# A change to a kernel

A Trainium2 kernel in raw Bass. Each change is traced through the code before it is run; then its result is given, and at the end why.

## The inputs

The reference program's inputs, by name, type and shape:

~~~text
x: float32 [4, 1024, 512]
ctx_1024: float32 [4, 64, 512]
mask_BxSxS2_bk0: bool [4, 1024, 64]
L0_attn_in_proj_w: float32 [2048, 512]
L0_attn_conv_w: float32 [1024, 128, 4]
L0_attn_conv_b: float32 [1024]
L0_attn_ln_g: float32 [1024]
L0_attn_ln_b: float32 [1024]
L0_attn_fc_w: float32 [512, 1024]
L0_attn_fc_b: float32 [512]
L0_attn_cproj_w: float32 [1024, 512]
L0_attn_cproj_b: float32 [1024]
L0_attn_out_w: float32 [512, 1024]
L0_xattn_Wq: float32 [512, 512]
L0_xattn_bq: float32 [512]
L0_xattn_Wk: float32 [512, 512]
L0_xattn_bk: float32 [512]
L0_xattn_Wv: float32 [512, 512]
L0_xattn_bv: float32 [512]
L0_xattn_Wo: float32 [512, 512]
L0_xattn_bo: float32 [512]
L0_ffn_Wg: float32 [512, 8]
L0_ffn_We: float32 [512, 512]
L0_ffn_be: float32 [512]
~~~

## The kernel

This version passes the check below. Parts that the changes do not touch are left out, as marked.

~~~python
from contextlib import ExitStack
import concourse.bass as bass
from concourse import mybir
ALU = mybir.AluOpType
ACT = mybir.ActivationFunctionType
AX = mybir.AxisListType
F32 = mybir.dt.float32
F16 = mybir.dt.float16
BF16 = mybir.dt.bfloat16
P = 128
B, S, D = 4, 1024, 512
I = 1024
MID = 512
TAPS, GROUPS = 4, 8
KEYS, HEADS = 64, 8
E = 8
CAP = B * S // E
EPS = 1e-5
TILE = 512
SUBS = TILE // P
HALVES = S // TILE
# ... lines 22 to 28 stand in the diff
BIG = 1e30
W_SCALE = 2.0 ** 8
LN_SCALE = 2.0 ** 8
P_SCALE = 2.0 ** 6
H_SCALE = 2.0 ** 7
MID_SCALE = 2.0 ** 6
W2_SCALE = H_SCALE * W_SCALE / MID_SCALE
# ... lines 36 to 40 left out
def at_least(eng, sem, value):
    if isinstance(value, int) and value <= 0:
        return
    eng.wait_ge(sem, value)
def product3(pe, out, chunks, start=True, stop=True):
    last = len(chunks) - 1
    for n, (l_hi, l_lo, r_hi, r_lo) in enumerate(chunks):
        pe.matmul(out, l_hi, r_hi, start=start and n == 0, stop=False)
        pe.matmul(out, l_hi, r_lo, start=False, stop=False)
        mm = pe.matmul(out, l_lo, r_hi, start=False, stop=stop and n == last)
    return mm
# ... lines 52 to 54 left out
):
    x_v = x.rearrange("b (h s p) d -> b h p s d", h=HALVES, p=P)
    x1_dram = nc.dram_tensor("x1_scratch", (B * HALVES, P, SUBS, D), F32).ap()
    out_v = out.rearrange("b (s p) d -> (b s) p d", p=P)
    m_dram = nc.dram_tensor("m_scratch", (B, P, 2, KD, HEADS * KEYS), F16).ap()
    vw_dram = nc.dram_tensor("vw_scratch", (B, P, 2, PAIRS, D), F16).ap()
    top = ExitStack()
    with top:
        def sem(name):
            return top.enter_context(nc.semaphore(name))
        def sb_in(stack):
            return lambda name, shape, dt=F32: stack.enter_context(nc.sbuf_tensor(name, shape, dt))
        bank = [top.enter_context(nc.psum_tensor(f"bank{n}", [P, 512], F32)) for n in range(8)]
# ... lines 68 to 77 left out
        xs = sb("xs", [P, HALVES, SUBS, D])
        xn = sb("xn", [P, SUBS, D])
# ... lines 80 to 83 left out
        in_w = sb("in_w", [P, 2, KD, 2 * I], F16)
        conv_fc_w = sb("conv_fc_w", [P, 2 * GROUPS * TAPS * P + 2 * KI * MID], F16)
        conv_w = conv_fc_w[:, 0:2 * GROUPS * TAPS * P].rearrange("p (t g k o) -> p t g k o", t=2, g=GROUPS, k=TAPS)
        fc_w = conv_fc_w[:, 2 * GROUPS * TAPS * P:].rearrange("p (t k n) -> p t k n", t=2, k=KI)
        m_w = in_w[:, :, :, :].rearrange("p t k n -> p (t k n)").rearrange(
            "p (b t k n) -> p b t k n", b=B, t=2, k=KD)
        vw_w = conv_fc_w[:, :].rearrange("p (b t k n) -> p b t k n", b=B, t=2, k=PAIRS)
        mid_stack = ExitStack()
        mb = sb_in(mid_stack)
        out_w = mb("out_w", [P, 2, KI, D], F16)
        w2 = mb("w2", [P, 2, KD, D], F16)
        fc_g_row = mb("fc_g_row", [P, MID])
# ... lines 96 to 101 stand in the diff
        bn_done, mv_done, va_done, rs_done = sem("bn_done"), sem("mv_done"), sem("va_done"), sem("rs_done")
        nm_done, nb_done = sem("nm_done"), sem("nb_done")
        xn_done = sem("xn_done")
        resid_done = sem("resid_done")
# ... lines 106 to 111 stand in the diff
        h_hi, h_lo, h_sq, h_sum, q_sum = sem("h_hi"), sem("h_lo"), sem("h_sq"), sem("h_sum"), sem("q_sum")
        stats_done = sem("stats_done")
        ln2_mneg, ln2_e2, ln2_msq, ln2_v, ln2_r = (sem("ln2_mneg"), sem("ln2_e2"), sem("ln2_msq"),
                                                   sem("ln2_v"), sem("ln2_r"))
        fc_done, t_done, u_done, silu_done = sem("fc_done"), sem("t_done"), sem("u_done"), sem("silu_done")
# ... lines 117 to 124 stand in the diff
            pe.wait_ge(xn_done, SUBS * t + s + 1)
            at_least(pe, xt_lo, SUBS * t + s)
            for k in range(KD):
                tr = pe.transpose(XT_B[:, k * P:(k + 1) * P], xn[:, s, k * P:(k + 1) * P], ident[:, :])
            tr.then_inc(xt_tr, 1)
        def xt_hi_part(act, t, s):
            act.wait_ge(xt_tr, SUBS * t + s + 1)
            at_least(act, ipg, GROUPS * t)
            act.activation(xT[:, 0, :, s * P:(s + 1) * P],
                           XT_B[:, :].rearrange("p (k n) -> p k n", k=KD), ACT.Copy)\
               .then_inc(xt_hi, 1)
        def normalise_x(act, t, half, s):
# ... lines 137 to 139 left out
            act.activation(xn[:, s, :], xs[:, half, s, :], ACT.Identity, bias=nb[:, s:s + 1],
                           scale=rs[:, s:s + 1]).then_inc(xn_done, 1)
# ... lines 142 to 145 left out
        def ln_var(dve, t):
            carry(dve, pad_dve[:, :], (bn_done, SUBS * t + SUBS), (xn_done, SUBS * t))
            for s in range(SUBS):
                ins = dve.bn_aggr(mv[:, s, :], bn[:, s, :])
# ... lines 150 to 154 left out
        def xt_lo_part(dve, t, s):
            dve.wait_ge(xt_hi, SUBS * t + s + 1)
            r = slice(s * P, (s + 1) * P)
            dve.tensor_tensor(xT[:, 1, :, r], XT_B[:, :].rearrange("p (k n) -> p k n", k=KD),
                              xT[:, 0, :, r], ALU.subtract).then_inc(xt_lo, 1)
# ... lines 160 to 165 left out
        def residual(pool, t, half):
            for s in range(SUBS):
                pool.wait_ge(xn_done, SUBS * t + s + 1)
                pool.tensor_tensor(xs[:, half, s, :], xs[:, half, s, :], out_b_row[:, :], ALU.add)\
# ... lines 170 to 198 stand in the diff
        p_job = sem("p_job")
        p_hi = sem("p_hi")
        p_evac = sem("p_evac")
# ... lines 202 to 207 stand in the diff
        K_JOB, V_JOB, HB_JOB, M_JOB = 0, KD, 2 * KD, 2 * KD + PAIRS
        VW_JOB = M_JOB + KD * PAIRS
        FC_B_JOB, FC_G_JOB, OUT_B_JOB = [VW_JOB + B * PAIRS + n for n in range(3)]
        W2_JOB = OUT_B_JOB + 1
        JOBS = W2_JOB + KD
        def job_bank(n):
# ... lines 214 to 225 stand in the diff
                return hi, lo, raw_conv[:, q * 2048:(q + 1) * 2048], W_SCALE
            if n < IN_PIECE:
                q = n - OUT_PIECE
# ... lines 229 to 235 stand in the diff
        def vw_out(n):
            return vw_stage[:, n % VW_SLOTS, :, :]
        def prep_over(eng):
            eng.wait_ge(p_evac, JOBS)
            eng.wait_ge(p_wlo, PIECES)
        def prep_sp(sp):
# ... lines 242 to 249 stand in the diff
                sp.dma_start(vec[:, 4 * KI + n * KD:4 * KI + (n + 1) * KD], v).then_inc(landed["small"], 16)
            sp.dma_start(ident[:, :], ident_in).then_inc(landed["small"], 16)
            sp.dma_start(tri_f, tri_in).then_inc(landed["small"], 16)
            sp.dma_start(prio[:, :], prio_in).then_inc(landed["small"], 16)
            sp.dma_start(masku[:, :, :], mask).then_inc(landed["small"], 16)
            sp.dma_start(fc_b_row[:, :], fc_b.partition_broadcast(P)).then_inc(landed["small"], 16)
# ... lines 256 to 262 stand in the diff
                sp.wait_ge(p_evac, M_JOB + PAIRS * (m + 1))
                for b in range(B):
                    sp.dma_start(m_dram[b, :, :, m, :], m_stage[m % 2][:, b, :, :]).then_inc(m_stored[m % 2], 16)
            out_raw = out_wT.rearrange(kn, p=P)
            for n in range(B * PAIRS):
                sp.wait_ge(p_evac, VW_JOB + n + 1)
                sp.dma_start(vw_dram[n // PAIRS, :, :, n % PAIRS, :], vw_out(n)).then_inc(vw_stored[n % VW_SLOTS], 16)
# ... lines 270 to 272 left out
                if n in (1, 7):
                    q = slice(0, KI // 2) if n == 1 else slice(KI // 2, KI)
                    sp.dma_start(raw_out[:, q, :], out_raw[:, q, :]).then_inc(landed["outw"], 16)
            sp.dma_start(xs[:, 0, :, :], x_v[0, 0]).then_inc(x_landed[0], 16)
# ... lines 277 to 287 stand in the diff
            pool.memset(vbd, 0.0).then_inc(p_const, 1)
            pool.memset(ones_b[:, :], 1.0).then_inc(p_const, 1)
# ... lines 290 to 295 stand in the diff
            def slot(n):
                at_least(pe, p_evac, n - 7)
# ... lines 298 to 305 stand in the diff
                    if k == KD - 1:
                        mm.then_inc(p_job, 1)
            pe.wait_ge(landed["wv"], 16)
            for m in range(KD):
                o = slot(V_JOB + m)[:, 0:B * KEYS]
                for k in range(KD):
                    mm = pe.matmul(o, wv_r[:, k, m * P:(m + 1) * P], ctx[:, k, :], start=(k == 0), stop=(k == KD - 1))
                mm.then_inc(p_job, 1)
            pe.wait_ge(p_evac, K_JOB + KD)
            for c in range(PAIRS):
                o = slot(HB_JOB + c)
                pe.matmul(o[:, :], bqv[:, c:c + 1].to_broadcast([P, P]), kbd[:, c, :, :].rearrange("p b n -> p (b n)"),
                          start=True, stop=True).then_inc(p_job, 1)
            pe.wait_ge(landed["wq"], 16)
            for m in range(KD):
                for c in range(PAIRS):
                    o = slot(M_JOB + PAIRS * m + c)
                    pe.matmul(o[:, :], wq_r[:, c, m * P:(m + 1) * P], kbd[:, c, :, :].rearrange("p b n -> p (b n)"),
                              start=True, stop=True).then_inc(p_job, 1)
            pe.wait_ge(landed["wo"], 16)
            pe.wait_ge(p_evac, V_JOB + KD)
            for b in range(B):
# ... lines 328 to 337 stand in the diff
            pe.wait_ge(p_wlo, FC_PIECE + FC_N)
            o = slot(FC_G_JOB)
            for k in range(KI):
                for q in range(2):
                    mm = pe.matmul(o[:, :], ones16[:, :], fc_w[:, q, k, :], start=(k + q == 0),
                                   stop=(k == KI - 1 and q == 1))
            mm.then_inc(p_job, 1)
            pe.wait_ge(p_vec, 5)
            pe.wait_ge(p_wlo, OUT_PIECE + OUT_N)
            product3(pe, slot(OUT_B_JOB)[:, :],
# ... lines 348 to 351 left out
            for m in range(KD):
                o = slot(W2_JOB + m)
                for k in range(KI):
                    if m == KD - 1 and k == KI // 2:
                        transpose_x(pe, 0, 2)
                    mm = pe.matmul(o[:, :], raw_cproj[:, k, m * P:(m + 1) * P], raw_out[:, k, :],
                                   start=(k == 0), stop=(k == KI - 1))
                mm.then_inc(p_job, 1)
# ... lines 360 to 364 left out
            transpose_x(pe, 0, 3)
            pe.wait_ge(p_whi, PIECES)
            pe.wait_ge(p_wlo, PIECES)
# ... lines 368 to 373 stand in the diff
                    n = PAIRS * m + c
                    act.wait_ge(p_job, M_JOB + n + 1)
                    if m < 2:
                        act.wait_ge(p_evac, V_JOB + KD)
                    else:
                        act.wait_ge(m_stored[m % 2], 16 * B)
# ... lines 380 to 386 stand in the diff
            for n in range(B * PAIRS):
                act.wait_ge(p_job, VW_JOB + n + 1)
                if n >= VW_SLOTS:
                    act.wait_ge(vw_stored[n % VW_SLOTS], 16 * (n // VW_SLOTS))
                act.activation(vw_out(n)[:, 0, :], job_bank(VW_JOB + n)[:, :],
                               ACT.Copy, scale=W_SCALE).then_inc(p_hi, 1)
                if n == 0:
# ... lines 394 to 403 stand in the diff
                act.wait_ge(vw_stored[n], 16 * B * PAIRS // VW_SLOTS)
            for m in range(KD):
# ... lines 406 to 419 stand in the diff
        def prep_dve(dve):
            def split(n):
                hi, lo, raw, scale = piece(n)
                dve.wait_ge(p_whi, n + 1)
                dve.scalar_tensor_tensor(lo, raw, scale, hi, ALU.mult, ALU.subtract).then_inc(p_wlo, 1)
            dve.memset(ones1[:, :], 1.0).then_inc(p_vec, 1)
            dve.wait_ge(landed["small"], 16 * SMALL)
            dve.tensor_scalar(g256[:, :], ln_gv, W_SCALE, None, ALU.mult).then_inc(p_vec, 1)
            dve.tensor_scalar(conv_bs[:, :], conv_bv, P_SCALE * W_SCALE, None, ALU.mult).then_inc(p_vec, 1)
            dve.tensor_copy(tri[:, :], tri_f).then_inc(p_vec, 1)
            for job, bd, bias, scale, const in ((K_JOB, kbd, bkv, 0.125 * W_SCALE, 1), (V_JOB, vbd, bvv, 1.0, 2)):
                dve.wait_ge(p_const, const)
                for m in range(KD):
                    dve.wait_ge(p_job, job + m + 1)
                    for q in range(2):
                        r = slice(64 * q, 64 * q + 64)
                        ins = dve.tensor_scalar(
# ... lines 437 to 439 left out
            for c in range(PAIRS):
                dve.wait_ge(p_job, HB_JOB + c + 1)
                dve.tensor_scalar(hbias[:, :, c * P:(c + 1) * P],
                                  job_bank(HB_JOB + c)[:, :].rearrange("p (b n) -> p b n", b=B),
                                  1.0 / W_SCALE, None, ALU.mult).then_inc(p_evac, 1)
            for m in range(KD):
                for c in range(PAIRS):
                    n = PAIRS * m + c
                    dve.wait_ge(p_hi, n + 1)
                    dve.tensor_tensor(m_out(n)[:, :, 1, :], job_bank(M_JOB + n)[:, :].rearrange("p (b n) -> p b n", b=B),
                                      m_out(n)[:, :, 0, :], ALU.subtract).then_inc(p_evac, 1)
                for k in (2 * m, 2 * m + 1):
                    split(FC_PIECE + k)
            for n in range(B * PAIRS):
# ... lines 454 to 460 stand in the diff
               .then_inc(p_vec, 1)
            for n in range(OUT_N):
                split(OUT_PIECE + n)
            dve.wait_ge(p_job, FC_B_JOB + 1)
            dve.tensor_tensor(fc_b_row[:, :], job_bank(FC_B_JOB)[:, :], fc_b_row[:, :], ALU.add).then_inc(p_evac, 1)
            dve.wait_ge(p_job, FC_G_JOB + 1)
            dve.tensor_scalar(fc_g_row[:, :], job_bank(FC_G_JOB)[:, :], H_SCALE, None, ALU.mult).then_inc(p_evac, 1)
# ... lines 468 to 473 left out
            for m in range(KD):
                if m >= 2:
                    xt_lo_part(dve, 0, m - 2)
                if m == KD - 1:
                    split(IN_PIECE + 2)
                    split(IN_PIECE + 3)
                    xt_lo_part(dve, 0, 2)
                dve.wait_ge(p_hi, (KD + B) * PAIRS + m + 1)
                dve.scalar_tensor_tensor(w2[:, 1, m, :], job_bank(W2_JOB + m)[:, :], W2_SCALE,
                                         w2[:, 0, m, :], ALU.mult, ALU.subtract).then_inc(p_evac, 1)
                if m == 1:
                    split(IN_PIECE)
                    split(IN_PIECE + 1)
            xt_lo_part(dve, 0, 3)
# ... lines 488 to 495 stand in the diff
        hsum = ab("hsum", [P, TILE])
        qsum = ab("qsum", [P, TILE])
        hT = ab("hT", [P, 2, KI, TILE], F16)
        mneg = ab("mneg", [P, SUBS])
        msq = ab("msq", [P, SUBS])
        e2 = ab("e2", [P, SUBS])
# ... lines 502 to 516 stand in the diff
            with sp.Fori(1, B - 1) as b:
                for half in range(HALVES):
                    tile(b, half, x_v[b + 1, half])
            tile(B - 1, 0, x1_dram[0])
            sp.wait_ge(ipg, TILES * GROUPS)
            sp.dma_start(m_w[:, 0], m_dram[0]).then_inc(m_landed[0], 16)
            sp.wait_ge(conv_done, TILES * GROUPS)
# ... lines 524 to 532 stand in the diff
                o = bank[1 if gate_half else 0]
                if g == 0:
                    at_least(pe, t_done, SUBS * t)
                    if not gate_half:
                        pe.wait_ge(xt_lo, SUBS * t + SUBS)
                elif gate_half:
# ... lines 539 to 562 stand in the diff
                    pe.wait_ge(h_done, GROUPS * t + GROUPS - 3 + s)
                r = slice(s * P, (s + 1) * P)
                for g in range(KI):
                    if s == 0:
                        pe.wait_ge(h_lo, GROUPS * t + g + 1)
                    mm = product3(pe, bank[s][:, :], [(hT[:, 0, g, r], hT[:, 1, g, r],
                                                       fc_w[:, 0, g, :], fc_w[:, 1, g, :])],
                                  start=(g == 0), stop=(g == KI - 1))
                mm.then_inc(fc_done, 1)
            def stats(t):
                pe.wait_ge(h_sum, GROUPS * t + GROUPS)
                pe.wait_ge(q_sum, GROUPS * t + GROUPS)
                for n, v in enumerate((hsum, qsum)):
                    for s in range(SUBS):
                        c = n * SUBS + s
                        mm = pe.matmul(ST_B[:, c:c + 1], v[:, s * P:(s + 1) * P], ones1[:, :],
                                       start=True, stop=True)
                mm.then_inc(stats_done, 1)
            def out_h(t, s):
# ... lines 582 to 586 left out
                mm = product3(pe, bank[OUT_BANK[s]][:, :],
# ... lines 588 to 639 left out
        def a_act(act):
            def mt_hi_part(t, s):
                act.wait_ge(mt_tr, SUBS * t + s + 1)
                at_least(act, out_done, SUBS * t + max(s - 1, 0))
                act.activation(mT[:, s % 2, 0, :, :], MT_B[:, :].rearrange("p (k n) -> p k n", k=KD),
                               ACT.Copy, scale=MID_SCALE).then_inc(mt_hi, 1)
# ... lines 646 to 652 stand in the diff
                    if g < GROUPS:
# ... lines 654 to 667 stand in the diff
                        act.activation(hT[:, 0, q, :], hh[:, q % 2, :], ACT.Copy,
                                       scale=H_SCALE / (P_SCALE * W_SCALE)).then_inc(h_hi, 1)
                        at_least(act, q_sum, GROUPS * t + max(q - 1, 0))
                        act.activation(sq[:, q % 2, :], hh[:, q % 2, :], ACT.Square,
                                       scale=1.0 / (P_SCALE * W_SCALE)).then_inc(h_sq, 1)
# ... lines 673 to 694 left out
        def a_dve(dve):
            def p_part(t, half, g):
                n = GROUPS * t + g + 1
# ... lines 698 to 723 stand in the diff
                                         hT[:, 0, g, :], ALU.mult, ALU.subtract).then_inc(h_lo, 1)
            def ln2_stats(t):
                dve.wait_ge(stats_done, t + 1)
                dve.tensor_scalar(mneg[:, :], ST_B[:, 0:SUBS], -1.0 / (P_SCALE * W_SCALE * I), None, ALU.mult)\
                   .then_inc(ln2_mneg, 1)
                dve.tensor_scalar(e2[:, :], ST_B[:, SUBS:2 * SUBS], FC_SQ / I, EPS * FC_SQ, ALU.mult, ALU.add)\
# ... lines 730 to 734 left out
                dve.wait_ge(ln2_e2, t + 1)
                dve.tensor_tensor(v2[:, :], e2[:, :], msq[:, :], ALU.subtract).then_inc(ln2_v, 1)
# ... lines 737 to 749 stand in the diff
                dve.scalar_tensor_tensor(mT[:, s % 2, 1, :, :], MT_B[:, :].rearrange("p (k n) -> p k n", k=KD),
                                         MID_SCALE, mT[:, s % 2, 0, :, :], ALU.mult, ALU.subtract)\
                   .then_inc(mt_lo, 1)
            def x1_part(t, half, s):
# ... lines 754 to 767 stand in the diff
                        ln_var(dve, t + 1)
                    if g >= 1:
# ... lines 770 to 848 left out
        bias = cb_("bias", [P, 2, HEADS, KEYS])
# ... lines 850 to 855 left out
        e8, den, rden = cb_("e8", [P, E]), cb_("den", [P, 1]), cb_("rden", [P, 1])
        kv, kept, gk, gf = cb_("kv", [P, E]), cb_("kept", [P, 1]), cb_("gk", [P, 1]), cb_("gf", [P, 1])
# ... lines 858 to 875 left out
                                                          sem("sub_done"), sem("ex_done"))
        su_done, ri_done, rw_done, pr_done, bo_done = (sem("su_done"), sem("ri_done"), sem("rw_done"),
# ... lines 878 to 887 stand in the diff
            return not isinstance(j, int) or 0 <= j < NSUB
        AHEAD = SUBS
# ... lines 890 to 902 left out
        def b_sp(sp):
            kn = "(k p) n -> p k n"
# ... lines 905 to 907 left out
            def step(b, k, j):
# ... lines 909 to 921 left out
        def b_pe(pe):
# ... lines 923 to 931 left out
            def step(b, k, j):
# ... lines 933 to 966 left out
                if real(w):
# ... lines 968 to 972 left out
                    at_least(pe, den_done, w)
                    product3(pe, R_B[:, 0:E], pairs(x3, wg_w, KD)).then_inc(r_done, 1)
                    at_least(pe, y_done, w)
                    product3(pe, WE_B[:, :], pairs(x3, we_w, KD)).then_inc(we_done, 1)
                    pe.wait_ge(oh_done, w + 1)
                    at_least(pe, kept_done, w)
                    pe.wait_ge(seen_done, w + 1)
                    pe.matmul(LOC_B[:, 0:E], tri[:, :], oh[:, :], start=True, stop=False)
# ... lines 981 to 989 stand in the diff
                act.wait_ge(w_landed["we"], 16)
                act.activation(we_w[:, 0, :, :], we_raw[:, :, :], ACT.Copy, scale=W_SCALE).then_inc(c_hi, 1)
                act.wait_ge(w_landed["wg"], 16)
                act.activation(wg_w[:, 0, :, :], wg_raw[:, :, :], ACT.Copy, scale=W_SCALE).then_inc(c_hi, 1)
            def normalise(n, q, src, xn, rs, nb, nb_done, tr, xn_done):
                act.wait_ge(nb_done, n + 1)
                at_least(act, tr, n - 1)
                act.activation(xn[:, q, :], src, ACT.Identity, bias=nb[:, q:q + 1], scale=rs[:, q:q + 1])\
# ... lines 998 to 1002 left out
            def step(b, k, j):
# ... lines 1004 to 1029 left out
        def b_pool(pool):
# ... lines 1031 to 1038 left out
            def step(b, k, j):
# ... lines 1040 to 1058 left out
                if real(s):
                    q = (k - S_AT) % 4
                    pool.wait_ge(rw_done, s + 1)
                    pool.tensor_tensor(ex[:, q, :, :], ex[:, q, :, :],
                                       rw[:, (k - S_AT) % 2, :].unsqueeze(2).to_broadcast([P, HEADS, KEYS]),
                                       ALU.mult).then_inc(pr_done, 1)
                if real(l):
# ... lines 1066 to 1068 left out
                        pool.wait_ge(xn_done, TILES * SUBS + l + 1)
                    r = xr[:, (k - LN2_AT) % RING, :]
                    pool.tensor_tensor(r, r, bo_row[:, :], ALU.add).then_inc(bo_done, 1)
# ... lines 1072 to 1078 stand in the diff
                    pool.wait_ge(y_done, w + 1)
                    r = xr[:, (k - WE_AT) % RING, :]
                    pool.tensor_tensor(r, r, gbe[:, :], ALU.add).then_inc(yb_done, 1)
            pool.wait_ge(c_mask, 1)
            pool.wait_ge(landed["small"], 16 * SMALL)
            steps(pool, step)
        def b_dve(dve):
            a_over(dve)
            dve.tensor_scalar(maskb[:, :, :], masku[:, :, :], BIG, -BIG, ALU.mult, ALU.add).then_inc(c_mask, 1)
            dve.memset(seen[:, :], 0.0).then_inc(seen_done, 1)
# ... lines 1089 to 1110 left out
            def step(b, k, j):
# ... lines 1112 to 1176 left out
                if real(w):
                    dve.wait_ge(den_done, w + 1)
                    dve.reciprocal(rden[:, :], den[:, :]).then_inc(rden_done, 1)
                    dve.wait_ge(loc_done, w + 1)
                    dve.scalar_tensor_tensor(kv[:, :], LOC_B[:, 0:E], float(CAP), oh[:, :], ALU.is_le, ALU.mult,
                                             accum_out=kept[:, :]).then_inc(kept_done, 1)
                    dve.tensor_tensor(seen[:, :], seen[:, :], oh[:, :], ALU.add).then_inc(seen_done, 1)
# ... lines 1184 to 1190 stand in the diff
                    dve.wait_ge(gk_done, w + 1)
                    r = xr[:, (k - WE_AT) % RING, :]
                    dve.scalar_tensor_tensor(r, WE_B[:, :], gk[:, :], r, ALU.mult, ALU.add).then_inc(y_done, 1)
            steps(dve, step)
# ... lines 1195 to 1221 left out
def kernel(**inputs):
# ... lines 1223 to 1229 left out
    conv = g["L0_attn_conv_w"].reshape(GROUPS, P, P, TAPS)
# ... lines 1231 to 1269 left out
~~~

## The check

Each version is built for the chip and then run in the instruction-level simulator with its race detector on. The run must end, and the outputs must be finite and agree with the reference within bounds. A version can fail by a data race, a semaphore race, a deadlock, NaN or inf, wrong values, a read of memory that it has not written, or a refusal by the build. The simulator fills memory that was never written with NaN and refuses most reads of bytes that still belong to an earlier tile.

## Change 1, to the kernel above

~~~diff
--- before.py
+++ after.py
@@ -22,7 +22,8 @@
 TILES = B * HALVES
 KD = D // P
 KI = I // P
-HALO = TAPS - 1
+HALF = TILE // 2
+HALO = TAPS // 2
 BSUBS = S // P
 NSUB = B * BSUBS
 PAIRS = HEADS // 2
@@ -96,6 +97,7 @@
         fc_b_row = mb("fc_b_row", [P, MID])
         out_b_row = mb("out_b_row", [P, D])
         conv_bs = mb("conv_bs", [P, GROUPS])
+        conv_d = mb("conv_d", [P, 2, GROUPS, TAPS // 2, P], F16)
         ones1 = mb("ones1", [P, 1])
         zero = mb("zero", [P, TILE])
         x_landed = [sem(f"x_landed{h}") for h in range(HALVES)]
@@ -106,6 +108,8 @@
         xt_tr, xt_hi, xt_lo = sem("xt_tr"), sem("xt_hi"), sem("xt_lo")
         iph, ipg = sem("iph"), sem("ipg")
         p_hi_done, p_lo_done, p_halo, p_ready = sem("p_hi_done"), sem("p_lo_done"), sem("p_halo"), sem("p_ready")
+        d_done, d_hi, d_lo = sem("d_done"), sem("d_hi"), sem("d_lo")
+        q2_done, o_done, eo_done = sem("q2_done"), sem("o_done"), sem("eo_done")
         gate_done = sem("gate_done")
         conv_done = sem("conv_done")
         h_done = sem("h_done")
@@ -117,8 +121,9 @@
         mt_tr, mt_hi, mt_lo = sem("mt_tr"), sem("mt_hi"), sem("mt_lo")
         h_used = sem("h_used")
         out_done, x1_done, x1_stored = sem("out_done"), sem("x1_done"), sem("x1_stored")
-        m_landed, vw_landed = [sem(f"m_landed{n}") for n in range(B)], [sem(f"vw_landed{n}") for n in range(B)]
+        m_landed, vw_landed = [[sem(f"{n}_landed_first"), sem(f"{n}_landed_rest")] for n in ("m", "vw")]
         OUT_BANK = [6, 7, 2, 3]
+        CONV_BANK = [(2, 3), (5, 6)]
         FC_SQ = (H_SCALE * W_SCALE) ** 2
         XT_B, MT_B, ST_B = bank[4], bank[5], bank[7]
         def transpose_x(pe, t, s):
@@ -170,29 +175,33 @@
                     .then_inc(resid_done, 1)
         prep = ExitStack()
         pb = sb_in(prep)
-        raw0 = pb("raw0", [P, KD * 2 * I])
+        raw0 = pb("raw0", [P, (KD - 1) * 2 * I])
         raw1 = pb("raw1", [P, 4 * KD * D])
-        kbd, vbd = [xs[:, h, :, :].rearrange("p c (b n) -> p c b n", b=B) for h in range(2)]
+        kbd = xs[:, 0, :, :].rearrange("p c (b n) -> p c b n", b=B)
+        vbd = w2[:, :, :, :].rearrange("p t k n -> p (t k n)").bitcast(F32).rearrange("p (c b n) -> p c b n", c=PAIRS, b=B)
+        raw2 = xs[:, 1, :, :].rearrange("p s d -> p (s d)")
         ctx = xn[:, 0:2, :].rearrange("p s d -> p (s d)").rearrange("p (k n) -> p k n", k=KD)
         VW_SLOTS = 4
         vw_stage = xT[:, :, :, :].rearrange("p t k n -> p (t k) n").rearrange("p (s t) n -> p s t n", s=VW_SLOTS)
         ones16 = pb("ones16", [P, P], F16)
+        raw_conv_d = xn[:, :, :].rearrange("p s d -> p (s d)")
         cb16 = pb("cb16", [P, 2, KI], F16)
         vec = pb("vec", [P, 4 * KI + 3 * KD])
         g256 = pb("g256", [P, KI])
         tri_f = xn[:, 2, 0:P]
         conv_bv, ln_gv, ln_bv, cproj_bv = [vec[:, n * KI:(n + 1) * KI] for n in range(4)]
         bqv, bkv, bvv = [vec[:, 4 * KI + n * KD:4 * KI + (n + 1) * KD] for n in range(3)]
-        raw_in = raw0[:, :].rearrange("p (k n) -> p k n", k=KD)
+        raw_in = [raw0[:, k * 2 * I:(k + 1) * 2 * I] for k in range(KD - 1)] + [raw2]
         raw_conv = raw0[:, 0:GROUPS * TAPS * P]
-        raw_fc = raw0[:, KD * I:2 * KD * I].rearrange("p (k n) -> p k n", k=KI)
+        raw_fc_half = [r.rearrange("p (k n) -> p k n", n=MID) for r in (raw0[:, GROUPS * TAPS * P:], raw2)]
+        raw_fc = [raw_fc_half[k // (KI // 2)][:, k % (KI // 2), :] for k in range(KI)]
         wk_r, wv_r, wq_r, wo_r = [raw1[:, n * KD * D:(n + 1) * KD * D].rearrange("p (k n) -> p k n", k=KD)
                                   for n in range(4)]
         m_stage = [raw1[:, n * KD * D:(n + 1) * KD * D].bitcast(F16).rearrange(
             "p (b t n) -> p b t n", b=B, t=2) for n in range(2)]
         raw_out = raw1[:, 0:KI * D].rearrange("p (k n) -> p k n", k=KI)
         raw_cproj = raw1[:, KI * D:2 * KI * D].rearrange("p (k n) -> p k n", k=KI)
-        names = ["small", "ctx0", "ctx1", "wk0", "wk1", "wv", "wq", "wo", "in0", "in1", "conv", "fc", "outw", "cproj"]
+        names = ["small", "k0", "k1", "wv", "wq", "wo", "in", "conv", "fc", "outw", "cproj"]
         landed = {n: sem(f"landed_{n}") for n in names}
         SMALL = 13
         p_const = sem("p_const")
@@ -202,6 +211,7 @@
         p_whi = sem("p_whi")
         p_wlo = sem("p_wlo")
         p_vec = sem("p_vec")
+        p_dif = sem("p_dif")
         p_cb = sem("p_cb")
         m_stored = [sem(f"m_stored{n}") for n in range(2)]
         vw_stored = [sem(f"vw_stored{n}") for n in range(VW_SLOTS)]
@@ -214,12 +224,17 @@
             return bank[(n - JOBS) % 8]
         IN_N, CONV_N, FC_N, OUT_N = KD, 2, KI, 2
         FC_PIECE, CONV_PIECE = 0, FC_N
-        OUT_PIECE, IN_PIECE = FC_N + CONV_N, FC_N + CONV_N + OUT_N
+        CONV_D_PIECE = FC_N + CONV_N
+        OUT_PIECE = CONV_D_PIECE + 1
+        IN_PIECE = OUT_PIECE + OUT_N
         PIECES = IN_PIECE + IN_N
         def piece(n):
             if n < CONV_PIECE:
                 k = n
-                return fc_w[:, 0, k, :], fc_w[:, 1, k, :], raw_fc[:, k, :], g256[:, k:k + 1]
+                return fc_w[:, 0, k, :], fc_w[:, 1, k, :], raw_fc[k], g256[:, k:k + 1]
+            if n == CONV_D_PIECE:
+                hi, lo = [conv_d[:, t, :, :, :].rearrange("p g k o -> p (g k o)") for t in range(2)]
+                return hi, lo, raw_conv_d, W_SCALE
             if n < OUT_PIECE:
                 q = n - CONV_PIECE
                 hi, lo = [conv_w[:, t, 4 * q:4 * q + 4, :, :].rearrange("p g k o -> p (g k o)") for t in range(2)]
@@ -229,7 +244,7 @@
                 hi, lo = [out_w[:, t, 4 * q:4 * q + 4, :].rearrange("p k n -> p (k n)") for t in range(2)]
                 return hi, lo, raw_out[:, 4 * q:4 * q + 4, :].rearrange("p k n -> p (k n)"), W_SCALE
             k = n - IN_PIECE
-            return in_w[:, 0, k, :], in_w[:, 1, k, :], raw_in[:, k, :], W_SCALE
+            return in_w[:, 0, k, :], in_w[:, 1, k, :], raw_in[k], W_SCALE
         def m_out(n):
             m, c = n // PAIRS, n % PAIRS
             return m_stage[m % 2][:, :, :, c * P:(c + 1) * P]
@@ -242,8 +257,8 @@
             kn = "(k p) n -> p k n"
             for n in range(2):
                 q = slice(2 * n, 2 * n + 2)
-                sp.dma_start(ctx[:, q, :], ctxT.rearrange(kn, p=P)[:, q, :]).then_inc(landed[f"ctx{n}"], 16)
-                sp.dma_start(wk_r[:, q, :], Wk.rearrange(kn, p=P)[:, q, :]).then_inc(landed[f"wk{n}"], 16)
+                sp.dma_start(ctx[:, q, :], ctxT.rearrange(kn, p=P)[:, q, :]).then_inc(landed[f"k{n}"], 16)
+                sp.dma_start(wk_r[:, q, :], Wk.rearrange(kn, p=P)[:, q, :]).then_inc(landed[f"k{n}"], 16)
             for n, v in enumerate([conv_b, ln_g, ln_b, cproj_b]):
                 sp.dma_start(vec[:, n * KI:(n + 1) * KI], v).then_inc(landed["small"], 16)
             for n, v in enumerate([bq, bk, bv]):
@@ -256,7 +271,9 @@
             sp.dma_start(bo_row[:, :], bo.partition_broadcast(P)).then_inc(landed["small"], 16)
             sp.dma_start(wv_r, Wv.rearrange(kn, p=P)).then_inc(landed["wv"], 16)
             sp.dma_start(wq_r, WqT.rearrange(kn, p=P)).then_inc(landed["wq"], 16)
-            sp.dma_start(raw_fc, fc_wT.rearrange(kn, p=P)).then_inc(landed["fc"], 16)
+            for h in range(2):
+                q = slice(h * KI // 2, (h + 1) * KI // 2)
+                sp.dma_start(raw_fc_half[h], fc_wT.rearrange(kn, p=P)[:, q, :]).then_inc(landed["fc"], 16)
             sp.dma_start(wo_r, Wo.rearrange(kn, p=P)).then_inc(landed["wo"], 16)
             sp.dma_start(raw_conv, conv_wT).then_inc(landed["conv"], 16)
             for m in range(KD):
@@ -277,11 +294,11 @@
             sp.dma_start(raw_cproj, cproj_w.rearrange(kn, p=P)).then_inc(landed["cproj"], 16)
             sp.wait_ge(p_whi, OUT_PIECE)
             sp.wait_ge(p_wlo, OUT_PIECE)
-            in_v = in_wT.rearrange(kn, p=P)
-            for n in range(2):
-                if n == 1:
-                    sp.wait_ge(p_job, FC_B_JOB + 1)
-                sp.dma_start(raw_in[:, 2 * n:2 * n + 2, :], in_v[:, 2 * n:2 * n + 2, :]).then_inc(landed[f"in{n}"], 16)
+            sp.wait_ge(p_job, FC_B_JOB + 1)
+            for k in range(KD):
+                sp.dma_start(raw_in[k], in_wT[k * P:(k + 1) * P, :]).then_inc(landed["in"], 16)
+            sp.wait_ge(p_whi, PIECES)
+            sp.wait_ge(p_wlo, PIECES)
             sp.dma_start(xs[:, 1, :, :], x_v[0, 1]).then_inc(x_landed[1], 16)
         def prep_pool(pool):
             pool.memset(kbd, 0.0).then_inc(p_const, 1)
@@ -290,6 +307,12 @@
             pool.memset(mhalf[:, :], -0.5).then_inc(p_const, 1)
             pool.memset(zero[:, :], 0.0).then_inc(p_const, 1)
             pool.memset(ones16[:, :], 1.0).then_inc(p_const, 1)
+            pool.wait_ge(landed["conv"], 16)
+            pool.wait_ge(p_job, V_JOB + KD)
+            pool.wait_ge(p_vec, 5)
+            taps = raw_conv.rearrange("p (g q o) -> p g q o", q=2, o=P)
+            pool.tensor_tensor(raw_conv_d.rearrange("p (g o) -> p g o", o=P), taps[:, :, 0, :], taps[:, :, 1, :],
+                               ALU.subtract).then_inc(p_dif, 1)
             pool.wait_ge(p_const, 6)
             ln_factors(pool, 0)
         def prep_pe(pe):
@@ -298,8 +321,7 @@
                 return job_bank(n)
             for k in range(KD):
                 if k % 2 == 0:
-                    pe.wait_ge(landed[f"ctx{k // 2}"], 16)
-                    pe.wait_ge(landed[f"wk{k // 2}"], 16)
+                    pe.wait_ge(landed[f"k{k // 2}"], 32)
                 for m in range(KD):
                     mm = pe.matmul(slot(K_JOB + m)[:, 0:B * KEYS], wk_r[:, k, m * P:(m + 1) * P], ctx[:, k, :],
                                    start=(k == 0), stop=(k == KD - 1))
@@ -328,10 +350,10 @@
                 for c in range(PAIRS):
                     o = slot(VW_JOB + PAIRS * b + c)
                     pe.matmul(o[:, :], vbd[:, c, b, :], wo_r[:, c, :], start=True, stop=True).then_inc(p_job, 1)
-            pe.wait_ge(landed["fc"], 16)
+            pe.wait_ge(landed["fc"], 32)
             o = slot(FC_B_JOB)
             for k in range(KI):
-                mm = pe.matmul(o[:, :], ln_bv[:, k:k + 1].to_broadcast([P, P]), raw_fc[:, k, :],
+                mm = pe.matmul(o[:, :], ln_bv[:, k:k + 1].to_broadcast([P, P]), raw_fc[k],
                                start=(k == 0), stop=(k == KI - 1))
             mm.then_inc(p_job, 1)
             pe.wait_ge(p_const, 6)
@@ -368,6 +390,8 @@
         def prep_act(act):
             def split(n):
                 hi, lo, raw, scale = piece(n)
+                if n == IN_PIECE:
+                    act.wait_ge(landed["in"], 16 * KD)
                 act.activation(hi, raw, ACT.Copy, scale=scale).then_inc(p_whi, 1)
             for m in range(KD):
                 for c in range(PAIRS):
@@ -380,7 +404,7 @@
                     act.activation(m_out(n)[:, :, 0, :], job_bank(M_JOB + n)[:, :].rearrange("p (b n) -> p b n", b=B),
                                    ACT.Copy).then_inc(p_hi, 1)
                 if m == 0:
-                    act.wait_ge(landed["fc"], 16)
+                    act.wait_ge(landed["fc"], 32)
                     act.wait_ge(p_vec, 2)
                 for k in (2 * m, 2 * m + 1):
                     split(FC_PIECE + k)
@@ -394,10 +418,14 @@
                     act.wait_ge(landed["conv"], 16)
                 if n in (0, 4):
                     split(CONV_PIECE + n // 4)
+                if n == 8:
+                    act.wait_ge(p_dif, 1)
+                    split(CONV_D_PIECE)
             act.activation(cb16[:, 0, :], cproj_bv, ACT.Copy, scale=W_SCALE).then_inc(p_cb, 1)
             act.wait_ge(landed["outw"], 32)
             for n in range(OUT_N):
                 split(OUT_PIECE + n)
+            act.wait_ge(p_wlo, OUT_PIECE)
             for s in range(SUBS):
                 normalise_x(act, 0, 0, s)
             for n in range(VW_SLOTS):
@@ -406,14 +434,12 @@
                 if m >= 2:
                     xt_hi_part(act, 0, m - 2)
                 if m == KD - 1:
-                    act.wait_ge(landed["in1"], 16)
                     split(IN_PIECE + 2)
                     split(IN_PIECE + 3)
                     xt_hi_part(act, 0, 2)
                 act.wait_ge(p_job, W2_JOB + m + 1)
                 act.activation(w2[:, 0, m, :], job_bank(W2_JOB + m)[:, :], ACT.Copy, scale=W2_SCALE).then_inc(p_hi, 1)
                 if m == 1:
-                    act.wait_ge(landed["in0"], 16)
                     split(IN_PIECE)
                     split(IN_PIECE + 1)
             xt_hi_part(act, 0, 3)
@@ -454,7 +480,7 @@
                 dve.wait_ge(p_hi, KD * PAIRS + n + 1)
                 dve.scalar_tensor_tensor(vw_out(n)[:, 1, :], job_bank(VW_JOB + n)[:, :], W_SCALE,
                                          vw_out(n)[:, 0, :], ALU.mult, ALU.subtract).then_inc(p_evac, 1)
-                if n in (0, 4):
+                if n in (0, 4, 8):
                     split(CONV_PIECE + n // 4)
             dve.wait_ge(p_cb, 1)
             dve.scalar_tensor_tensor(cb16[:, 1, :], cproj_bv, W_SCALE, cb16[:, 0, :], ALU.mult, ALU.subtract)\
@@ -488,8 +514,10 @@
         prep.close()
         pha = ExitStack()
         ab = sb_in(pha)
-        pp = ab("pp", [P, 2, 2, HALO + TILE + 1], F16)
-        tails = ab("tails", [P, GROUPS, 2, HALO], F16)
+        cv = ab("cv", [P, 2, 2 * 3, HALO + HALF], F16)
+        tails = ab("tails", [P, GROUPS, 2 * 3, HALO], F16)
+        dif = ab("dif", [P, HALF])
+        q2b = ab("q2b", [P, HALF])
         gate = ab("gate", [P, 2, TILE])
         hh = ab("hh", [P, 2, TILE])
         sq = ab("sq", [P, 2, TILE])
@@ -502,15 +530,14 @@
         v2 = ab("v2", [P, SUBS])
         r2 = ab("r2", [P, SUBS])
         tb = ab("tb", [P, 2, MID])
-        ub = ab("ub", [P, 2, MID])
         mm_s = ab("mm_s", [P, SUBS, MID])
         mT = ab("mT", [P, 2, 2, KD, P], F16)
-        x1o = ab("x1o", [P, SUBS, D])
         def a_sp(sp):
             def tile(b, half, rows):
                 t = HALVES * b + half
                 sp.wait_ge(x1_done, SUBS * t + SUBS)
-                sp.dma_start(x1_dram[t], x1o[:, :, :]).then_inc(x1_stored, 16)
+                sp.dma_start(x1_dram[t], xs[:, half, :, :]).then_inc(x1_stored, 16)
+                sp.wait_ge(x1_stored, 16 * t + 16)
                 sp.dma_start(xs[:, half, :, :], rows).then_inc(x_landed[half], 16)
             for half in range(HALVES):
                 tile(0, half, x_v[1, half])
@@ -524,9 +551,9 @@
             for n in range(B):
                 if n == B // 2:
                     sp.wait_ge(fc_done, TILES * SUBS)
-                sp.dma_start(vw_w[:, n], vw_dram[n]).then_inc(vw_landed[n], 16)
+                sp.dma_start(vw_w[:, n], vw_dram[n]).then_inc(vw_landed[min(n, 1)], 16)
                 if n + 1 < B:
-                    sp.dma_start(m_w[:, n + 1], m_dram[n + 1]).then_inc(m_landed[n + 1], 16)
+                    sp.dma_start(m_w[:, n + 1], m_dram[n + 1]).then_inc(m_landed[1], 16)
             tile(B - 1, 1, x1_dram[1])
         def a_pe(pe):
             def in_proj(t, g, gate_half):
@@ -539,24 +566,30 @@
                     pe.wait_ge(gate_done, GROUPS * t + g)
                 else:
                     pe.wait_ge(p_lo_done, GROUPS * t + g)
+                    pe.wait_ge(d_done, GROUPS * t + g)
                 c = (I if gate_half else 0) + g * P
                 product3(pe, o[:, :], [(in_w[:, 0, k, c:c + P], in_w[:, 1, k, c:c + P],
                                         xT[:, 0, k, :], xT[:, 1, k, :]) for k in range(KD)])\
                     .then_inc(ipg if gate_half else iph, 1)
             def conv(t, g):
-                o = bank[2 + g % 2]
+                q23, q1 = bank[CONV_BANK[g % 2][0]], bank[CONV_BANK[g % 2][1]]
                 if g < 2:
                     at_least(pe, x1_done, SUBS * t)
                 else:
                     pe.wait_ge(h_done, GROUPS * t + g - 1)
                 pe.wait_ge(p_halo, GROUPS * t + g + 1)
                 pe.wait_ge(p_ready, GROUPS * t + g + 1)
-                product3(pe, o[:, :], [(conv_w[:, 0, g, k, :], conv_w[:, 1, g, k, :],
-                                        pp[:, g % 2, 0, k:k + TILE], pp[:, g % 2, 1, k:k + TILE])
-                                       for k in range(TAPS)]).then_inc(conv_done, 1)
+                def taps(w, k0, step, row, c0, n):
+                    return [(w[:, 0, g, k0 + step * i, :], w[:, 1, g, k0 + step * i, :],
+                             cv[:, g % 2, row, c0 + i:c0 + i + n], cv[:, g % 2, 3 + row, c0 + i:c0 + i + n])
+                            for i in range(2)]
+                product3(pe, q1[:, 0:HALF + 1], taps(conv_w, 0, 2, 1, 0, HALF + 1))
+                product3(pe, q23[:, 0:HALF], taps(conv_w, 1, 2, 0, 1, HALF))
+                product3(pe, q23[:, HALF:TILE], taps(conv_d, 0, 1, 2, 1, HALF)).then_inc(conv_done, 1)
             def fc(t, s):
                 if s == 0:
                     pe.wait_ge(p_lo_done, GROUPS * t + GROUPS)
+                    pe.wait_ge(d_done, GROUPS * t + GROUPS)
                 elif s == 1:
                     pe.wait_ge(gate_done, GROUPS * t + GROUPS)
                 else:
@@ -646,7 +679,7 @@
             def silu_m(t, s):
                 act.wait_ge(u_done, SUBS * t + s + 1)
                 at_least(act, mt_tr, SUBS * t)
-                act.activation(mm_s[:, s, :], ub[:, s % 2, :], ACT.Silu).then_inc(silu_done, 1)
+                act.activation(mm_s[:, s, :], tb[:, s % 2, :], ACT.Silu).then_inc(silu_done, 1)
             def tile(b, half):
                 t = HALVES * b + half
                 for g in range(GROUPS + 1):
@@ -654,14 +687,25 @@
                         before = GROUPS * t + max(g - 1, 0)
                         act.wait_ge(iph, GROUPS * t + g + 1)
                         at_least(act, conv_done, before)
-                        act.activation(pp[:, g % 2, 0, HALO:HALO + TILE], bank[0][:, :], ACT.Copy,
-                                       scale=P_SCALE / (W_SCALE * LN_SCALE)).then_inc(p_hi_done, 1)
+                        act.activation(cv[:, g % 2, 0:2, HALO:HALO + HALF],
+                                       bank[0][:, :].rearrange("p (i q) -> p q i", q=2), ACT.Copy,
+                                       scale=P_SCALE / (W_SCALE * LN_SCALE))
+                        at_least(act, d_lo, GROUPS * t + g)
+                        act.activation(dif[:, :], bank[0][:, :].rearrange("p (i q) -> p q i", q=2)[:, 1, :],
+                                       ACT.Copy).then_inc(p_hi_done, 1)
                         act.wait_ge(ipg, GROUPS * t + g + 1)
                         at_least(act, h_done, before)
                         act.activation(gate[:, g % 2, :], bank[1][:, :], ACT.Silu,
                                        scale=1.0 / (W_SCALE * LN_SCALE)).then_inc(gate_done, 1)
+                        act.wait_ge(d_done, GROUPS * t + g + 1)
+                        act.activation(cv[:, g % 2, 2, HALO:HALO + HALF], dif[:, :], ACT.Copy,
+                                       scale=P_SCALE / (W_SCALE * LN_SCALE)).then_inc(d_hi, 1)
                     if g >= 1:
                         q = g - 1
+                        act.wait_ge(conv_done, GROUPS * t + q + 1)
+                        at_least(act, o_done, GROUPS * t + q)
+                        act.activation(q2b[:, :], bank[CONV_BANK[q % 2][0]][:, 0:HALF], ACT.Identity,
+                                       bias=conv_bs[:, q:q + 1], scale=1.0).then_inc(q2_done, 1)
                         act.wait_ge(h_done, GROUPS * t + q + 1)
                         if q == 0:
                             at_least(act, h_used, t)
@@ -698,26 +742,45 @@
                 sl = g % 2
                 at_least(dve, conv_done, GROUPS * t + max(g - 1, 0))
                 if half == 0:
-                    dve.memset(pp[:, sl, :, 0:HALO], 0.0).then_inc(p_halo, 1)
+                    dve.memset(cv[:, sl, :, 0:HALO], 0.0).then_inc(p_halo, 1)
                 else:
-                    dve.tensor_copy(pp[:, sl, :, 0:HALO], tails[:, g, :, :]).then_inc(p_halo, 1)
+                    dve.tensor_copy(cv[:, sl, :, 0:HALO], tails[:, g, :, :]).then_inc(p_halo, 1)
                 dve.wait_ge(p_hi_done, n)
-                dve.scalar_tensor_tensor(pp[:, sl, 1, HALO:HALO + TILE], bank[0][:, :],
-                                         P_SCALE / (W_SCALE * LN_SCALE), pp[:, sl, 0, HALO:HALO + TILE],
-                                         ALU.mult, ALU.subtract).then_inc(p_lo_done, 1)
+                tokens = bank[0][:, :].rearrange("p (i q) -> p q i", q=2)
+                dve.tensor_tensor(dif[:, :], tokens[:, 0, :], dif[:, :], ALU.subtract).then_inc(d_done, 1)
+                for q in range(2):
+                    ins = dve.scalar_tensor_tensor(cv[:, sl, 3 + q, HALO:HALO + HALF], tokens[:, q, :],
+                                                   P_SCALE / (W_SCALE * LN_SCALE), cv[:, sl, q, HALO:HALO + HALF],
+                                                   ALU.mult, ALU.subtract)
+                ins.then_inc(p_lo_done, 1)
+            def d_part(t, g):
+                n = GROUPS * t + g + 1
+                sl = g % 2
+                dve.wait_ge(d_hi, n)
+                dve.scalar_tensor_tensor(cv[:, sl, 5, HALO:HALO + HALF], dif[:, :], P_SCALE / (W_SCALE * LN_SCALE),
+                                         cv[:, sl, 2, HALO:HALO + HALF], ALU.mult, ALU.subtract).then_inc(d_lo, 1)
+                dve.wait_ge(d_lo, n)
                 dve.wait_ge(p_lo_done, n)
                 dve.wait_ge(p_halo, n)
-                dve.tensor_copy(tails[:, g, :, :], pp[:, sl, :, TILE:TILE + HALO]).then_inc(p_ready, 1)
+                dve.tensor_copy(tails[:, g, :, :], cv[:, sl, :, HALF:HALF + HALO]).then_inc(p_ready, 1)
             def h_part(t, g):
                 n = GROUPS * t + g + 1
                 before = GROUPS * t + max(g - 1, 0)
+                q23, q1 = bank[CONV_BANK[g % 2][0]], bank[CONV_BANK[g % 2][1]]
                 dve.wait_ge(conv_done, n)
-                dve.wait_ge(gate_done, n)
+                dve.wait_ge(q2_done, n)
                 at_least(dve, h_hi, before)
                 at_least(dve, h_sq, before)
                 at_least(dve, h_sum, before)
-                dve.scalar_tensor_tensor(hh[:, g % 2, :], bank[2 + g % 2][:, :], conv_bs[:, g:g + 1],
-                                         gate[:, g % 2, :], ALU.add, ALU.mult).then_inc(h_done, 1)
+                at_least(dve, h_lo, before)
+                eo = hh[:, g % 2, :].rearrange("p (i q) -> p q i", q=2)
+                dve.tensor_tensor(eo[:, 0, :], q1[:, 0:HALF], q2b[:, :], ALU.add)
+                dve.tensor_tensor(eo[:, 1, :], q1[:, 1:HALF + 1], q2b[:, :], ALU.add).then_inc(o_done, 1)
+                dve.wait_ge(o_done, n)
+                dve.tensor_tensor(eo[:, 1, :], q23[:, HALF:TILE], eo[:, 1, :], ALU.add).then_inc(eo_done, 1)
+                dve.wait_ge(gate_done, n)
+                dve.wait_ge(eo_done, n)
+                dve.tensor_tensor(hh[:, g % 2, :], hh[:, g % 2, :], gate[:, g % 2, :], ALU.mult).then_inc(h_done, 1)
             def h_lo_part(t, g):
                 dve.wait_ge(h_hi, GROUPS * t + g + 1)
                 dve.scalar_tensor_tensor(hT[:, 1, g, :], hh[:, g % 2, :], H_SCALE / (P_SCALE * W_SCALE),
@@ -737,13 +800,13 @@
             def tu(t, s):
                 n = SUBS * t + s + 1
                 dve.wait_ge(fc_done, n)
+                at_least(dve, silu_done, SUBS * t + max(s - 1, 0))
                 dve.scalar_tensor_tensor(tb[:, s % 2, :], fc_g_row[:, :], mneg[:, s:s + 1], bank[s][:, :],
                                          ALU.mult, ALU.add).then_inc(t_done, 1)
                 if s == 0:
                     dve.wait_ge(ln2_r, t + 1)
                 dve.wait_ge(t_done, n)
-                at_least(dve, silu_done, SUBS * t + max(s - 1, 0))
-                dve.scalar_tensor_tensor(ub[:, s % 2, :], tb[:, s % 2, :], r2[:, s:s + 1], fc_b_row[:, :],
+                dve.scalar_tensor_tensor(tb[:, s % 2, :], tb[:, s % 2, :], r2[:, s:s + 1], fc_b_row[:, :],
                                          ALU.mult, ALU.add).then_inc(u_done, 1)
             def mt_lo_part(t, s):
                 dve.wait_ge(mt_hi, SUBS * t + s + 1)
@@ -754,14 +817,14 @@
                 dve.wait_ge(out_done, SUBS * t + s + 1)
                 if s == 0:
                     dve.wait_ge(resid_done, SUBS * t + SUBS)
-                    at_least(dve, x1_stored, 16 * t)
-                dve.scalar_tensor_tensor(x1o[:, s, :], bank[OUT_BANK[s]][:, :], 1.0 / (H_SCALE * W_SCALE),
+                dve.scalar_tensor_tensor(xs[:, half, s, :], bank[OUT_BANK[s]][:, :], 1.0 / (H_SCALE * W_SCALE),
                                          xs[:, half, s, :], ALU.mult, ALU.add).then_inc(x1_done, 1)
             def tile(b, half):
                 t = HALVES * b + half
                 for g in range(GROUPS + 1):
                     if g < GROUPS:
                         p_part(t, half, g)
+                        d_part(t, g)
                     if 2 <= g < 2 + SUBS:
                         ln_stats(dve, t + 1, 1 - half, g - 2, b + half)
                     if g == 2 + SUBS:
@@ -878,10 +941,10 @@
                                                        sem("pr_done"), sem("bo_done"))
         x2_done, lm_done, nl_done, eqp_done, pm_done, oh_done = (sem("x2_done"), sem("lm_done"), sem("nl_done"),
                                                                  sem("eqp_done"), sem("pm_done"), sem("oh_done"))
-        seen_done, den_done, rden_done, kept_done, gk_done, y_done, gate_f, gbe_done, yb_done = (sem("seen_done"), sem("den_done"),
+        seen_done, den_done, rden_done, kept_done, gk_done, y_done, gbe_done, yb_done = (sem("seen_done"), sem("den_done"),
                                                                       sem("rden_done"), sem("kept_done"),
-                                                                      sem("gk_done"), sem("y_done"), sem("gate_f"),
-    sem("gbe_done"), sem("yb_done"))
+                                                                      sem("gk_done"), sem("y_done"),
+                                                                      sem("gbe_done"), sem("yb_done"))
         LN2_AT, T2_AT, S_AT, PV_AT, WE_AT = 2, 3, 4, 6, 7
         STEPS_TAIL = WE_AT
         def real(j):
@@ -981,9 +1044,8 @@
                     pe.matmul(LOC_B[:, 0:E], ones_b[:, :], seen[:, :], start=False, stop=True)\
                       .then_inc(loc_done, 1)
             def all_loaded(pe):
-                for n in range(1, B):
-                    pe.wait_ge(m_landed[n], 16)
-                    pe.wait_ge(vw_landed[n], 16)
+                pe.wait_ge(m_landed[1], 16 * (B - 1))
+                pe.wait_ge(vw_landed[1], 16 * (B - 1))
             steps(pe, step, all_loaded)
         def b_act(act):
             def split_weights():
@@ -1072,7 +1134,7 @@
                 if real(w):
                     if isinstance(b, int) and w == 0:
                         pool.wait_ge(w_landed["be"], 16)
-                    pool.wait_ge(gate_f, w + 1)
+                    pool.wait_ge(gk_done, w + 1)
                     at_least(pool, yb_done, w)
                     pool.tensor_tensor(gbe[:, :], be_row[:, :], gf[:, :].to_broadcast([P, D]), ALU.mult).then_inc(gbe_done, 1)
                     pool.wait_ge(gbe_done, w + 1)
@@ -1184,7 +1246,7 @@
                     dve.wait_ge(kept_done, w + 1)
                     dve.wait_ge(rden_done, w + 1)
                     at_least(dve, gbe_done, w)
-                    dve.tensor_tensor(gf[:, :], kept[:, :], rden[:, :], ALU.mult).then_inc(gate_f, 1)
+                    dve.tensor_tensor(gf[:, :], kept[:, :], rden[:, :], ALU.mult)
                     dve.scalar_tensor_tensor(gk[:, :], kept[:, :], S_SCALE, rden[:, :], ALU.mult, ALU.mult)\
                        .then_inc(gk_done, 1)
                     dve.wait_ge(we_done, w + 1)
~~~

### Trace

1. Hunks in the diff's order.
 - Constants: `HALF` = 256, `HALO` 3 -> 2. New `conv_d` tile, [128, 2, 8, 2, 128] F16, 8192 B per partition.
 - New semaphores `d_done, d_hi, d_lo, q2_done, o_done, eo_done`. `m_landed`/`vw_landed` shrink to two each. `CONV_BANK` = banks (2,3),(5,6).
 - Prep: `raw0` loses 2048 fp32; `vbd` moves into `w2`; `raw2` is `xs[:, 1]`; `raw_conv_d` is all of `xn`; fc and in_w raw data are split over `raw0` and `raw2`; `landed` names are merged; `p_dif` is new; there is one more piece, `CONV_D_PIECE` = 10, so `OUT_PIECE` = 11.
 - prep_sp: fc arrives in two DMAs, in_w in four; the `xs[:, 1]` load waits for all pieces.
 - prep_pool: a subtraction into `raw_conv_d`, behind `landed["conv"]`, `p_job` and `p_vec`.
 - prep_pe, prep_act, prep_dve: waits of 32 and 64; a third conv split at n = 8; a `p_wlo` wait before `normalise_x`.
 - Phase A: `cv`, `tails`, `dif`, `q2b` replace `pp`; `ub` and `x1o` go; a_sp stores from `xs` and waits; conv makes three products; ACT and DVE get `d_part`, `q2b` and new `h_part` work.
 - Phase B: the loaded waits are merged and `gate_f` is replaced by `gk_done`.

2. Space. In prep, `raw0` gives back 2048*4 = 8192 B and `conv_d` takes 8192 B: zero growth. In phase A: `cv` 2*6*258*2 = 6192 against `pp` 2*2*516*2 = 4128, so +2064; `tails` 192 against 96, so +96; `dif` and `q2b` +2048; `ub` -4096; `x1o` -8192; `conv_d` +8192. The sum is +112 B. The total cannot be formed because other allocations are left out.

3. Conv algebra. Are the three products the same filter? With e = even and o = odd tokens, `cv` column j holds index j-2. `taps(conv_w, 0, 2, 1, 0, HALF + 1)` gives q1[j] = w0 o[j-2] + w2 o[j-1], with last column 0+1+257 = 258, the row's length. The first half of `q23` is w1 e[j-1] + w3 e[j], and the second is (w0-w1) d[j-1] + (w2-w3) d[j] with d = e - o. The even output w3 e + w1 e[-1] + w2 o[-1] + w0 o[-2] is q1[j] + q2. The odd output is q1[j+1] + q2 + q3, since the w0, w2 parts of o and the w1, w3 parts of e cancel. `h_part` adds exactly these, with the bias once through `q2b`. The values are right.

4. The two groups in `q23`: the second `start` clears the bank's written-bits. By the Trainium skill's PSUM page this clears bits and not data, and the first group is already stopped, so its 256 columns stay.

5. Conv banks 5 and 6 against MT_B and OUT_BANK. conv(t,1) waits `x1_done` >= 4t, which follows every out matmul and its mT reads. The MT transposes of tile t need fc's output, and fc at s = 0 waits `h_lo` up to 8t+8, behind h 7, the last reader of (5,6). For fc s = 2, `h_done` >= 8t+7 covers g = 6, the last user of bank 2; s = 3 waits 8t+8. These accesses are ordered.

6. `dif` has one buffer. ACT rewrites it only after `at_least(act, d_lo, GROUPS * t + g)`, so d_part of g-1 has read it. DVE overwrites it after `p_hi_done`, and ACT reads it after `d_done`. Bank 0 is refilled after both `p_lo_done` and `d_done`.

7. Moved prep buffers. `raw2` receives fc half 1, is read by splits 4..7 and the FC_B job, and is reloaded after `p_whi`, `p_wlo` >= 11 and `p_job` >= FC_B_JOB + 1. `vbd` in `w2` is last read by the VW jobs, and ACT writes `w2` after a W2 job's `p_job`, later on the same PE queue. `raw_conv_d` overlaps `ctx` (xn rows 0, 1) and `tri_f` (row 2). The Pool must therefore wait for the V jobs and for the `tri` copy; `p_job` V_JOB + KD covers `ctx`. Which `p_vec` value covers `tri`?

8. The increments of `p_vec` in prep_dve, in queue order:
 - `dve.memset(ones1[:, :], 1.0)` -> 1.
 - `g256` -> 2, matching ACT's `act.wait_ge(p_vec, 2)` before the fc pieces.
 - `conv_bs` -> 3.
 - `dve.tensor_copy(tri[:, :], tri_f)` -> 4.
 - `cb16[:, 1, :]`, after the VW loop and `dve.wait_ge(p_cb, 1)` -> 5.
 PE's `pe.wait_ge(p_vec, 5)` before the OUT_B product agrees with 5 meaning that cb16 is complete. The tri copy is 4, yet the Pool waits `pool.wait_ge(p_vec, 5)`.

9. Can value 5 arrive before the Pool has run? Trace the VW loop.
 - ACT, n = 0 and 4: splits 8 and 9, `p_whi` = 10. At n = 8: `act.wait_ge(p_dif, 1)`, with `p_dif` at 0.
 - `p_dif` is incremented only by the Pool's subtraction, which stands behind `p_vec` >= 5.
 - ACT's `cb16[:, 0, :]` activation, which raises `p_cb`, follows the whole n loop on ACT's in-order queue, so `p_cb` stays 0.
 - DVE at n = 8: `split(CONV_PIECE + 2)` is piece 10 and waits `p_whi` >= 11, which ACT has not given. Even past that, DVE stops at `p_cb` >= 1 before the fifth `p_vec`.
 So the Pool waits for DVE, DVE for ACT, and ACT for the Pool.

10. Could a hidden line give one more `p_vec`? The printed prep_dve lines run without a gap from the memset to the K/V evacuation, whose three missing lines complete a `tensor_scalar` and the evacuation count. An extra early increment would let PE's wait for 5 pass before cb16's low part exists. The count of 5 at cb16 is therefore consistent. The printed Pool lines increment only `p_const` and `p_dif`.

11. Other stalled queues. PE can fill jobs at most eight ahead of `p_evac`, so it stops in the VW jobs or soon after. SP waits for `p_evac` on the next vw store. Nothing outside the cycle releases it.

12. Remaining places, briefly. `h_part` waits `h_lo` >= 8t+g-1, and the h_lo of g-2 has to be earlier on DVE because `hh` has two slots. a_sp's store of `xs` waits `x1_done`, then `x1_stored` 16t+16 before reloading: ordered. `gf` precedes `gk_done` on DVE's strict FIFO, so the Pool reads it after its write. PE's tile order in phase A is left out, so whether conv(g) could precede the gate projection of g is not decided.

13. Weighing. The prep cycle is met on every schedule, long before phase A, and does not depend on timing. Steps 2 to 7 show no earlier fault; only the unformed space total could refuse the build first. The forecast is a deadlock among Pool, ACT and DVE over `p_vec` 5, `p_dif` and `p_cb`/`p_whi`.

Verdict before the run: it deadlocks (chance of passing: 3 in 100).

### Result

The version deadlocked.

~~~text
DeadlockException: Deadlock detected!
simulate(): machine quiescent with 51 timeline(s) still parked — deadlock:
  core 0 I-10978: parked on SemWait { wait: SyncWait { sync_type: semaphore, id: 171, ant_name: Some("p_vec"), wait_mode: sem_ge_imm, wait_value: Some(5), wait_reg: None }, receive_overhead_ns: 35 }
  core 0 I-118: parked on SemWait { wait: SyncWait { sync_type: semaphore, id: 168, ant_name: Some("p_evac"), wait_mode: sem_ge_imm, wait_value: Some(38), wait_reg: None }, receive_overhead_ns: 0 }
  core 0 I-520: parked on SemWait { wait: SyncWait { sync_type: semaphore, id: 168, ant_name: Some("p_evac"), wait_mode: sem_ge_imm, wait_value: Some(38), wait_reg: None }, receive_overhead_ns: 29 }
~~~

## Trying a fix

Steps 8 and 9 found this. I-10978 is the Pool's wait for `p_vec` 5. The two waits for `p_evac` 38 match job 45's slot and the store at n = 9: DVE stopped after evacuation 37. The list of 51 is cut. `tri` needs only value 4.

~~~diff
--- before.py
+++ after.py
@@ -310,5 +310,5 @@
             pool.wait_ge(landed["conv"], 16)
             pool.wait_ge(p_job, V_JOB + KD)
-            pool.wait_ge(p_vec, 5)
+            pool.wait_ge(p_vec, 4)
             taps = raw_conv.rearrange("p (g q o) -> p g q o", q=2, o=P)
             pool.tensor_tensor(raw_conv_d.rearrange("p (g o) -> p g o", o=P), taps[:, :, 0, :], taps[:, :, 1, :],
~~~

Value 4 follows the copy out of `tri_f` and precedes the VW loop, so the Pool can raise `p_dif` while ACT and DVE go on. The fifth increment comes later on DVE's queue and cannot disturb the wait. Phase A was never reached: if PE runs conv(g) before the gate projection of g, `d_hi` closes a second cycle. Races in left-out lines are the other risk, though the printed order looks sound. Chance of passing: 77 in 100.

The patched version passed the check.

The run confirms that with a wait for 4 prep and phase A run to the end and that the outputs agree; the patched version was not run on a chip. The patch cures the fault: the wait still covers the `tri` copy before `raw_conv_d` overwrites `tri_f`, and gives up no part of the change. The forecast's second cycle through `d_hi` did not appear. The printed code shows no other place to mend.

## Why change 1 failed

The deciding rule is that each engine issues its queue in order, so a wait must not need an increment that comes only after work which itself waits for something behind that wait. It rests on the code's waits and the skill pages. Before the change the Pool wrote nothing into `xn` at this point and ACT's VW loop needed nothing that stands behind a `p_vec` wait on the Pool's queue, so no such cycle could form. A chip would hang too: the waits are unsatisfiable, a cause the page on debugging hangs names. Not run on a chip.

The trace in hindsight. The forecast of a deadlock was right, and by the real cause. Steps 8 and 9 decided it. In step 3, 258 is the end of the slice and the row's length; the last column read is 257, so the range still fits. Step 11's "in the VW jobs or soon after" fits PE parking at FC_G, just after them. Step 10 partly inferred from unprinted lines; the passing run of the patched version bears out that the fourth increment is reached before the VW loop's wait. That run also settles step 2's open space total and step 12's open PE order as far as the check goes. Step 12's order of `gf` rests on DVE's queue order; the patched version keeps those lines, and what a chip does there is not run.

To carry over. When a new wait on another engine joins an in-order prep sequence, count which increment reaches its value and check that this increment does not stand behind the work the wait feeds. Any count that covers the event that frees the buffer and is reached without that work will do; here that is 4, the count of the `tri` copy.
